# A change to a kernel

A Trainium2 kernel in raw Bass. Each change is traced through the code before it is run; then its result is given, and at the end why.

## The inputs

From the reference program:

~~~python
kernel_name = 'mk_perceiver_d2_seqx_r4_0e658d'
~~~

The reference program's inputs, by name, type and shape:

~~~text
x: float32 [16, 64, 256]
ctx_1024: float32 [16, 1024, 256]
mask_Bx1xSxS2_ik1: int32 [16, 1, 64, 1024]
L0_xattn_Wq: float32 [256, 256]
L0_xattn_bq: float32 [256]
L0_xattn_Wk: float32 [256, 256]
L0_xattn_bk: float32 [256]
L0_xattn_Wv: float32 [256, 256]
L0_xattn_bv: float32 [256]
L0_xattn_Wo: float32 [256, 256]
L0_xattn_bo: float32 [256]
L0_attn_w_qkv: float32 [768, 256]
L0_attn_wq_map: float32 [16, 16]
L0_attn_bq_map: float32 [16]
L0_attn_wk_map: float32 [16, 16]
L0_attn_bk_map: float32 [16]
L0_attn_w_out: float32 [256, 256]
L0_ffn_clip_x: float32 [1]
L0_ffn_clip_down: float32 [1]
L0_ffn_w_gate: float32 [704, 256]
L0_ffn_w_up: float32 [704, 256]
L0_ffn_w_down: float32 [256, 704]
L1_xattn_Wq: float32 [256, 256]
L1_xattn_bq: float32 [256]
L1_xattn_Wk: float32 [256, 256]
L1_xattn_bk: float32 [256]
L1_xattn_Wv: float32 [256, 256]
L1_xattn_bv: float32 [256]
L1_xattn_Wo: float32 [256, 256]
L1_xattn_bo: float32 [256]
L1_attn_Wq: float32 [16, 16, 16]
L1_attn_Wk: float32 [16, 16, 16]
L1_attn_Wv: float32 [16, 16, 16]
L1_attn_W_O: float32 [256, 256]
L1_ffn_w_gate: float32 [704, 256]
L1_ffn_w_up: float32 [704, 256]
L1_ffn_w_down: float32 [256, 704]
~~~

## The kernel

This version passes the check below. Parts that the changes do not touch are left out, as marked.

~~~python
from contextlib import ExitStack, contextmanager
import numpy as np
import concourse.bass as bass
from concourse import mybir
ALU = mybir.AluOpType
# ... lines 6 to 11 stand in the diff
B, S, D = 16, 64, 256
CTX = 1024
H, HD = 16, 16
FF = 704
FD = 2 * HD
TILES = B * S // P
KD = D // P
HPC = P // HD
IC = -(-FF // P)
I_LAST = FF - (IC - 1) * P
# ... lines 22 to 27 left out
ROUND = 1.5 * 2.0**23
PAIRS = H // 2
NCH = CTX // P
def constants():
    p = np.arange(P)
    ident = np.eye(P, dtype=np.float32)
    head_scale = ((p[:, None] // HD) == np.arange(HPC)[None, :]) * np.float32(HD**-0.5)
    feat_mask = ((p[:, None] // FD) % 2 == np.arange(2)[None, :]) * 1.0
    quad_scale = (((p[:, None] // HD) % 4) == np.arange(4)[None, :]) * np.float32(HD**-0.5)
    pair_ones = ((p[:, None] // S) == (np.arange(2 * HD)[None, :] // HD)) * 1.0
    key, query = p[:, None], p[None, :]
    causal = ((key // S) == (query // S)) & (key <= query)
    small = np.concatenate([head_scale, feat_mask, quad_scale, pair_ones], axis=1)
# ... lines 41 to 53 left out
def wait(eng, sem, count):
    if isinstance(count, int) and count <= 0:
        return
    eng.wait_ge(sem, count)
# ... lines 58 to 60 left out
    def sem(name):
        made.append(nc.alloc_semaphore(f"{prefix}_{name}"))
        return made[-1]
# ... lines 64 to 66 left out
class Core:
    def __init__(self, nc, ctx, dram):
        self.nc, self.dram = nc, dram
        def sb(name, shape, dt=F32):
            return ctx.enter_context(nc.sbuf_tensor(name, shape, dt))
        self.lat = sb("lat", [P, TILES, D])
        self.xnT = sb("xnT", [P, KD, B * S])
# ... lines 74 to 76 left out
        self.small = sb("small", [P, HPC + 2 + 4 + 2 * HD])
        self.causal_kq = sb("causal_kq", [P, P])
        self.causal_add = sb("causal_add", [P, P])
        self.head_scale = self.small[:, 0:HPC]
        self.feat_mask = self.small[:, HPC:HPC + 2]
        self.quad_scale = self.small[:, HPC + 2:HPC + 6]
        self.pair_ones = self.small[:, HPC + 6:HPC + 6 + 2 * HD]
        self.bank = ctx.enter_context(nc.psum_tensor("bank", [P, 8, 512], F32))
class LayerNorm:
    def __init__(self, core, sb, sem):
        self.core = core
# ... lines 88 to 93 left out
    def on_vector(self, dve):
# ... lines 95 to 104 left out
        step(dve.tensor_tensor(self.fix[:, :], self.rstd[:, :], self.rstd[:, :], ALU.mult))
        step(dve.tensor_tensor(self.fix[:, :], self.fix[:, :], self.var[:, :], ALU.mult))
        step(dve.tensor_scalar(self.fix[:, :], self.fix[:, :], -0.5, 1.5, ALU.mult, ALU.add))
        step(dve.tensor_tensor(self.rstd[:, :], self.rstd[:, :], self.fix[:, :], ALU.mult))
        for t in range(TILES):
            dve.tensor_scalar(self.xn[:, t, :], self.core.lat[:, t, :], self.mv[:, t, 0:1], self.rstd[:, t:t + 1],
                              ALU.subtract, ALU.mult).then_inc(self.xn_ready, 1)
    def on_scalar(self, act):
        act.wait_ge(self.var_ready, 1)
# ... lines 114 to 120 stand in the diff
        sem = ctx.enter_context(semaphores(nc, f"cq{layer}"))
        ln = LayerNorm(core, sb, sem)
        xn, xn_ready = ln.xn, ln.xn_ready
# ... lines 124 to 130 stand in the diff
            if first:
                sp.dma_start(core.lat[:, :, :], d["x"]).then_inc(x_loaded, 16)
                sp.dma_start(core.ident[:, :], d["c_ident"]).then_inc(const_loaded, 16)
                sp.dma_start(core.small[:, :], d["c_small"]).then_inc(const_loaded, 16)
                sp.dma_start(core.causal_kq[:, :], d["c_causal_kq"]).then_inc(const_loaded, 16)
# ... lines 136 to 141 stand in the diff
                dve.wait_ge(x_loaded, 16)
            ln.on_vector(dve)
            if first:
                dve.wait_ge(const_loaded, 64)
                dve.tensor_copy(core.ident_bf[:, :], core.ident[:, :]).then_inc(identb, 1)
                dve.memset(core.ones_row[:, :], 1.0).then_inc(identb, 1)
        @block.tensor
        def _(pe):
# ... lines 150 to 158 left out
            for half in range(2):
                pe.wait_ge(xnT_ready, 2 * (half + 1))
                for m in range(KD):
# ... lines 162 to 165 left out
                    mm.then_inc(q_ready, 1)
        @block.scalar
        def _(act):
            ln.on_scalar(act)
            for half in range(2):
                act.wait_ge(tr_ready, 4 * (half + 1))
                for k in range(KD):
                    nc.scalar.activation(core.xnT[:, k, half * 512:(half + 1) * 512],
                                         core.bank[:, 2 * half + k, :], ACT.Copy).then_inc(xnT_ready, 1)
            act.wait_ge(w_loaded, 32)
# ... lines 176 to 186 stand in the diff
        def sb(name, shape, dt=F32):
            return ctx.enter_context(nc.sbuf_tensor(f"ca{layer}_{name}", shape, dt))
        sem = ctx.enter_context(semaphores(nc, f"ca{layer}"))
# ... lines 190 to 198 stand in the diff
        row_sum = sb("row_sum", [P, 2, PAIRS])
        inv_sum = sb("inv_sum", [P, PAIRS])
        spread = sb("spread", [P, PAIRS, 2 * HD])
        inv_rows = sb("inv_rows", [P, KD, P])
        scaled = sb("scaled", [P, KD, P])
        if masked:
            mask_i = sb("mask_i", [P, 2, CTX], I32)
            mask_add = sb("mask_add", [P, 2, CTX])
            neg_logit = sb("neg_logit", [P, 2, CTX])
            zero, gate, pool_gate = sb("zero", [P, 1]), sb("gate", [P, 2]), sb("pool_gate", [P, 2])
            zero_set = sem("zero_set")
# ... lines 210 to 222 stand in the diff
        spread_step, spread_ready = sem("spread_step"), sem("spread_ready")
        inv_ready = sem("inv_ready")
        inv_copied = sem("inv_copied")
        scaled_ready = sem("scaled_ready")
        out_taken = sem("out_taken")
        block = ctx.enter_context(nc.Block())
        def tiles(eng, body):
            body(0, False)
            with eng.Fori(1, TILES - 1) as t:
                body(t, False)
            body(TILES - 1, True)
        @block.sync
        def _(sp):
            sp.dma_start(wk[:, :, :], d[f"L{layer}_xattn_Wk"]).then_inc(w_loaded, 16)
# ... lines 237 to 272 stand in the diff
        @block.tensor
        def _(pe):
            def project(b, u, c, tt):
# ... lines 276 to 293 stand in the diff
                for x, (ready, taken) in enumerate(((trA_ready, trA_taken), (trB_ready, trB_taken))):
                    wait(pe, taken, g)
                    for n in range(4):
                        tr = pe.transpose(bank[:, TP + x, n * P:(n + 1) * P],
                                          prob[:, par, (4 * x + n) * P:(4 * x + n + 1) * P], core.ident[:, :])
                    tr.then_inc(ready, 1)
            def times_v(b, m, c):
# ... lines 301 to 306 stand in the diff
                    for j in range(4):
                        mm = pe.matmul(bank[32 * j:32 * j + 32, OB, m * P:(m + 1) * P],
                                       v[:, c, ch, m * P + 32 * j:m * P + 32 * j + 32], probT[:, m, ch, j, :],
                                       start=(ch == 0), stop=(ch == NCH - 1), tile_position=(0, 32 * j))
                mm.then_inc(pv_done, 1)
            def inverse_sums(b):
                pe.wait_ge(spread_ready, b + 1)
                for m in range(KD):
                    for j in range(4):
                        mm = pe.matmul(bank[32 * j:32 * j + 32, OB, (2 + m) * P:(3 + m) * P],
                                       spread[:, 4 * m + j, :], core.ident[:, :],
                                       start=True, stop=True, tile_position=(0, 32 * j))
                mm.then_inc(inv_ready, 1)
            def lagging(t, i):
                g = 2 * PAIRS * t + i
                if not (isinstance(g, int) and g == 0) and i <= 2 * PAIRS:
                    transposes(g - 1, (i + 1) % 2)
                if i % 4 == 1 and not (isinstance(g, int) and g == 1):
# ... lines 325 to 344 stand in the diff
                    lagging(t, i)
            pe.wait_ge(w_loaded, 64)
# ... lines 347 to 366 stand in the diff
                    wait(act, pv_done, 4 * t + i // 4 - 1)
                nc.scalar.activation(probT[:, (i // 4) % 2, 0:4, i % 4, :],
                                     bank[:, TP, :].rearrange("p (n q) -> p n q", q=P), ACT.Copy).then_inc(trA_taken, 1)
            def lagging(t, i):
# ... lines 371 to 377 stand in the diff
                    nc.scalar.activation(inv_rows[:, :, :], bank[:, OB, 2 * P:4 * P].rearrange(
                        "p (m q) -> p m q", m=KD), ACT.Copy).then_inc(inv_copied, 1)
            def body(t, last):
# ... lines 381 to 386 stand in the diff
                        wait(act, spread_ready, b - 1)
                    source = neg_logit[:, i % 2, :] if masked else \
                        bank[:, SC + 2 * (i % 2):SC + 2 * (i % 2) + 2, :].rearrange("p a n -> p (a n)")
# ... lines 390 to 407 stand in the diff
                dve.tensor_tensor(v[:, c, 2 * n:2 * n + 2, :], bank[:, PJ, :].rearrange("p (r d) -> p r d", r=2),
                                  bv[:, :].unsqueeze(1).broadcast_to([P, 2, D]), ALU.add).then_inc(proj_taken, 1)
            def take_transposes(t, i):
                dve.wait_ge(trB_ready, 2 * PAIRS * t + i + 1)
                if i % 4 == 0:
                    wait(dve, pv_done, 4 * t + i // 4 - 1)
                dve.tensor_copy(probT[:, (i // 4) % 2, 4:8, i % 4, :],
                                bank[:, TP + 1, :].rearrange("p (n q) -> p n q", q=P)).then_inc(trB_taken, 1)
            def lagging(t, i):
                g = 2 * PAIRS * t + i
                if not (isinstance(g, int) and g == 0) and i <= 2 * PAIRS:
                    take_transposes(t, i - 1)
                if i % PAIRS == 1 and not (isinstance(g, int) and g == 1):
                    b = 2 * t + i // PAIRS - 1
                    c = (i // PAIRS - 1) % 2
                    dve.wait_ge(exp_done, PAIRS * (b + 1))
                    wait(dve, inv_ready, b)
                    dve.reciprocal(inv_sum[:, :], row_sum[:, c, :]).then_inc(spread_step, 1)
                    dve.wait_ge(spread_step, b + 1)
# ... lines 427 to 432 stand in the diff
                                      inv_rows[:, :, :], ALU.mult).then_inc(scaled_ready, 1)
                    dve.wait_ge(scaled_ready, b + 1)
                    dve.tensor_tensor(attnT[:, :, bass.ds(S * b, S)], scaled[:, :, 0:S], scaled[:, :, S:2 * S],
                                      ALU.add).then_inc(out_taken, 1)
            def body(t, last):
                for i in range(2 * PAIRS):
                    c, p = i // PAIRS, i % PAIRS
                    b, g = 2 * t + c, 2 * PAIRS * t + i
                    if masked and p == 0:
                        dve.wait_ge(mask_ready, b + 1)
                    dve.wait_ge(scores_ready, g + 1)
                    wait(dve, exp_done, g - 1)
                    scores = bank[:, SC + 2 * (i % 2):SC + 2 * (i % 2) + 2, :].rearrange("p a n -> p (a n)")
                    if masked:
                        dve.memset(gate[:, i % 2:i % 2 + 1], 0.0)
                        dve.tensor_tensor_reduce(neg_logit[:, i % 2, :], scores, mask_add[:, c, :], -1.0, BIG,
                                                 ALU.add, ALU.min, neg_max[:, i % 2:i % 2 + 1]).then_inc(max_ready, 1)
# ... lines 450 to 462 stand in the diff
    with ExitStack() as ctx:
        def sb(name, shape, dt=F32):
            return ctx.enter_context(nc.sbuf_tensor(f"co{layer}_{name}", shape, dt))
        sem = ctx.enter_context(semaphores(nc, f"co{layer}"))
        wo, bo = sb("wo", [P, KD, D]), sb("bo", [P, D])
        w_loaded, bias_added, y_ready, y_taken = sem("w_loaded"), sem("bias_added"), sem("y_ready"), sem("y_taken")
        block = ctx.enter_context(nc.Block())
        @block.sync
        def _(sp):
            sp.dma_start(wo[:, :, :], d[f"L{layer}_xattn_Wo"]).then_inc(w_loaded, 16)
            sp.dma_start(bo[:, :], d[f"L{layer}_xattn_bo"].partition_broadcast(P)).then_inc(w_loaded, 16)
        @block.tensor
        def _(pe):
            pe.wait_ge(w_loaded, 32)
            for t in range(TILES):
                for k in range(KD):
                    mm = pe.matmul(core.bank[:, t, 0:D], core.attnT[:, k, t * P:(t + 1) * P], wo[:, k, :],
# ... lines 480 to 482 left out
        def _(pool):
            pool.wait_ge(w_loaded, 32)
            nc.gpsimd.tensor_tensor(core.lat[:, :, :], core.lat[:, :, :],
                                    bo[:, :].unsqueeze(1).broadcast_to([P, TILES, D]), ALU.add).then_inc(bias_added, 1)
# ... lines 487 to 493 left out
class HeadOutput:
    def __init__(self, core, sb, sem):
        self.core = core
# ... lines 497 to 524 left out
    def divide_on_vector(self, dve, t, bank_b, guard, cat_free):
# ... lines 526 to 532 left out
        dve.tensor_tensor(self.cat[:, t % 2, :].rearrange("p (h f) -> p h f", f=HD), o[:, :, 0:HD],
                          self.inv[:, t % 2, :].unsqueeze(2).broadcast_to([P, H, HD]),
                          ALU.mult).then_inc(self.cat_ready, 1)
def linear_attention(core):
    nc, d, bank = core.nc, core.dram, core.bank
    G = 2 * H
    with ExitStack() as ctx:
        def sb(name, shape, dt=F32):
            return ctx.enter_context(nc.sbuf_tensor(f"la_{name}", shape, dt))
        sem = ctx.enter_context(semaphores(nc, "la"))
# ... lines 543 to 546 left out
        zT = sb("zT", [P, 4, B * S])
        value = sb("value", [P, TILES, H, 2 * HD])
        pre = sb("pre", [P, 2, G, HD])
        top, low = sb("top", [P, 2, G]), sb("low", [P, 2, G])
# ... lines 551 to 570 left out
        block = ctx.enter_context(nc.Block())
# ... lines 572 to 581 left out
        def _(pool):
# ... lines 583 to 585 left out
            for t in range(TILES):
# ... lines 587 to 590 left out
                pool.tensor_tensor(dist[:, c, :, 1, :], low[:, c, :].unsqueeze(2).broadcast_to([P, G, HD]),
                                   pre[:, c, :, :], ALU.subtract).then_inc(dist_lo, 1)
# ... lines 593 to 595 left out
                pool.tensor_tensor(feat[:, c, :, :].rearrange("p g (s e) -> p (g s) e", e=HD),
                                   expd[:, c, :, :, :].rearrange("p g s e -> p (g s) e"),
                                   fsum[:, c, :].unsqueeze(2).broadcast_to([P, 2 * G, HD]),
                                   ALU.mult).then_inc(feat_ready, 1)
# ... lines 600 to 722 left out
        def _(dve):
            ln.on_vector(dve)
            dve.wait_ge(w_loaded, 96)
            def features(t):
# ... lines 727 to 733 left out
                dve.tensor_reduce(low[:, c, :], pre[:, c, :, :], AX.X, ALU.min).then_inc(ext_step, 1)
# ... lines 735 to 738 left out
                dve.tensor_tensor(dist[:, c, :, 0, :], pre[:, c, :, :],
                                  top[:, c, :].unsqueeze(2).broadcast_to([P, G, HD]),
                                  ALU.subtract).then_inc(dist_hi, 1)
# ... lines 742 to 752 left out
            for t in range(TILES + 1):
# ... lines 754 to 763 left out
                if t < TILES:
# ... lines 765 to 767 left out
                    dve.tensor_tensor(weight[:, c, :, :, :].rearrange("p j n q -> p (j n) q"),
                                      bank[:, 0:4, :].rearrange("p j (n q) -> p (j n) q", q=P),
                                      core.causal_kq[:, :].unsqueeze(1).broadcast_to([P, H, P]),
                                      ALU.mult).then_inc(weight_ready, 1)
# ... lines 772 to 775 left out
def int8_ffn(core):
    nc, d, bank = core.nc, core.dram, core.bank
    HALF = B * S // 2
    with ExitStack() as ctx:
        def sb(name, shape, dt=F32):
            return ctx.enter_context(nc.sbuf_tensor(f"qf_{name}", shape, dt))
        sem = ctx.enter_context(semaphores(nc, "qf"))
# ... lines 783 to 794 left out
        xiT = sb("xiT", [P, KD, B * S], BF16)
# ... lines 796 to 802 left out
        hid = sb("hid", [P, IC, B * S])
        h_mag = sb("h_mag", [P, 2 * IC])
        hi = sb("hi", [P, IC, B * S], BF16)
# ... lines 806 to 816 left out
        block = ctx.enter_context(nc.Block())
        rows = [P] * (IC - 1) + [I_LAST]
# ... lines 819 to 829 left out
        def weight_pieces():
            for x in range(2):
                for c in range(IC):
                    yield x, c, rows[c], x * IC + c
# ... lines 834 to 836 left out
        def _(dve):
# ... lines 838 to 851 left out
            dve.tensor_scalar(w_scale[:, :], w_mag[:, :], 1.0 / QMAX, None, ALU.mult).then_inc(w_step, 1)
# ... lines 853 to 855 left out
            for c in range(KD):
                dve.tensor_copy(down_wide[:, c, :], w_scale[:, 2 * IC + c:2 * IC + c + 1].broadcast_to([P, P]))\
                    .then_inc(wide_ready, 1)
            n = n + 2
            def activation_scale(x):
# ... lines 861 to 864 left out
                dve.scalar_tensor_tensor(a_scale[:, x:x + 1], bank[:, 7, P:P + 1], 1.0 / QMAX, sig[:, x:x + 1],
                                         ALU.mult, ALU.mult).then_inc(scale_step, 1)
# ... lines 867 to 870 left out
            for t in range(0, TILES, 2):
                dve.tensor_scalar(xr[:, t:t + 2, :], ln.xn[:, t:t + 2, :], a_inv[:, 0:1], ROUND, ALU.mult, ALU.add)\
# ... lines 873 to 877 left out
                dve.tensor_scalar(xi[:, t:t + 2, :], xr[:, t:t + 2, :], ROUND, None, ALU.subtract)\
                    .then_inc(xi_ready, 1)
            for x, c, r, col in weight_pieces():
                dve.tensor_scalar(w_raw[x][0:r, c, :], w_raw[x][0:r, c, :], w_inv[0:r, col:col + 1], ROUND,
                                  ALU.mult, ALU.add).then_inc(w_step, 1)
                n += 1
                dve.wait_ge(w_step, n)
                dve.tensor_scalar(w_int[x][0:r, c, :], w_raw[x][0:r, c, :], ROUND, None, ALU.subtract)\
                    .then_inc(w_ready, 1)
            dve.tensor_scalar(row_scale[:, :], w_scale[:, 0:2 * IC], a_scale[:, 0:1], None, ALU.mult)\
                .then_inc(scale_ready, 1)
            dve.wait_ge(scale_ready, 1)
            for n in range(2 * IC):
                half, c = n // IC, n % IC
                r = rows[c]
                dve.wait_ge(silu_ready, n + 1)
                h = hid[0:r, c, half * HALF:(half + 1) * HALF]
                dve.scalar_tensor_tensor(h, bank[0:r, 2 * (n % 3) + 1, :], row_scale[0:r, IC + c:IC + c + 1],
                                         gated[0:r, n % 2, :], ALU.mult, ALU.mult).then_inc(hid_ready, 1)
# ... lines 897 to 902 left out
            for t in range(TILES):
                for part, (r, cs) in enumerate(((P, slice(0, IC - 1)), (I_LAST, slice(IC - 1, IC)))):
                    h = hid[0:r, cs, t * P:(t + 1) * P]
                    dve.tensor_scalar(h, h, a_inv[0:r, 1:2], ROUND, ALU.mult, ALU.add).then_inc(hr_ready, 1)
                    dve.wait_ge(hr_ready, 4 * t + 2 * part + 1)
                    dve.tensor_scalar(h, h, ROUND + QMAX, ROUND - QMAX - 1, ALU.min, ALU.max).then_inc(hr_ready, 1)
            dve.wait_ge(ds_taken, 1)
            for t in range(TILES):
                dve.wait_ge(y_ready, t + 1)
                dve.tensor_tensor(prod[:, t % 2, :], bank[:, t % 4, 0:D], down_scale[:, :], ALU.mult)\
                    .then_inc(prod_ready, 1)
                dve.wait_ge(prod_ready, t + 1)
                dve.scalar_tensor_tensor(core.lat[:, t, :], prod[:, t % 2, :], a_scale[:, 1:2], core.lat[:, t, :],
                                         ALU.mult, ALU.add).then_inc(y_taken, 1)
        @block.scalar
        def _(act):
# ... lines 919 to 925 left out
            for n in range(IC + 1):
                act.wait_ge(wt_ready, n + 1)
                b = bank[:, 4 + n % 2, 0:256].bitcast(BF16)
                if n < IC:
                    r = rows[n]
# ... lines 931 to 934 left out
                else:
                    for m in range(3):
# ... lines 937 to 939 left out
                        for x in range(2):
                            r = rows[2 * m + x]
# ... lines 942 to 945 left out
            for n in range(2 * IC):
                c = n % IC
                r = rows[c]
# ... lines 949 to 953 left out
            for t in range(TILES):
                act.wait_ge(hr_ready, 4 * (t + 1))
                act.activation(hi[:, 0:IC - 1, t * P:(t + 1) * P], hid[:, 0:IC - 1, t * P:(t + 1) * P], ACT.Copy,
                               bias=-ROUND).then_inc(hi_ready, 1)
                act.activation(hi[0:I_LAST, IC - 1, t * P:(t + 1) * P], hid[0:I_LAST, IC - 1, t * P:(t + 1) * P],
                               ACT.Copy, bias=-ROUND).then_inc(hi_ready, 1)
        @block.tensor
        def _(pe):
# ... lines 962 to 976 left out
            for n in range(IC + 3):
# ... lines 978 to 980 left out
                if n < IC:
                    r = rows[n]
# ... lines 983 to 988 left out
                else:
                    pe.wait_ge(w_ready, 2 * IC + KD)
                    for x in range(2):
                        c = 2 * (n - IC) + x
                        r = rows[c]
# ... lines 994 to 1005 left out
            for n in range(2 * IC):
                half, c = n // IC, n % IC
                r = rows[c]
# ... lines 1009 to 1016 left out
            for t in range(TILES):
# ... lines 1018 to 1020 left out
                for c in range(IC):
                    r = rows[c]
# ... lines 1023 to 1025 left out
def causal_attention(core):
    nc, d, bank = core.nc, core.dram, core.bank
    with ExitStack() as ctx:
        def sb(name, shape, dt=F32):
            return ctx.enter_context(nc.sbuf_tensor(f"sa_{name}", shape, dt))
        sem = ctx.enter_context(semaphores(nc, "sa"))
# ... lines 1032 to 1035 left out
        q4T = sb("q4T", [P, KD, 4, B * S])
        kT = sb("kT", [P, KD, B * S])
# ... lines 1038 to 1043 left out
        qk_ready, q_taken, k_taken = sem("qk_ready"), sem("q_taken"), sem("k_taken")
# ... lines 1045 to 1049 left out
        block = ctx.enter_context(nc.Block())
        BO, BB = 6, 7
        @block.sync
        def _(sp):
            for w, name in ((w_q, "Wq"), (w_k, "Wk"), (w_v, "Wv")):
                sp.dma_start(w[:, :, :], d[f"L1_attn_{name}"]).then_inc(w_loaded, 16)
            for c in range(2):
                sp.dma_start(w_o[c * S:(c + 1) * S, :, :], d["L1_attn_W_O"].rearrange("(u s) n -> s u n", s=S))\
# ... lines 1058 to 1064 left out
        def _(pe):
# ... lines 1066 to 1072 left out
            for n in range(8):
                half, m, w = n // 4, (n // 2) % 2, (w_q, w_k)[n % 2]
                pe.wait_ge(xnT_ready, 2 * (half + 1))
                if n >= 2:
                    pe.wait_ge(*((q_taken, 4 * (n // 2)), (k_taken, n // 2))[n % 2])
# ... lines 1078 to 1086 left out
            def scores(t):
                if t >= 1:
                    pe.wait_ge(logit_ready, t)
                for m in range(KD):
                    for r in range(2):
                        for s in range(4):
                            mm = pe.matmul(bank[:, 2 * m + r, s * P:(s + 1) * P],
                                           q4T[64 * r:64 * r + 64, m, s, t * P:(t + 1) * P],
                                           kT[64 * r:64 * r + 64, m, t * P:(t + 1) * P], start=True, stop=True)
                mm.then_inc(s_ready, 1)
            def output(t):
                ho.back_on_tensor(pe, t, BB)
                pe.wait_ge(ho.cat_ready, t + 1)
                for c in range(2):
                    rows = slice(c * S, (c + 1) * S)
                    scrambled = ho.cat[rows, t % 2, :].rearrange("s (r u) -> s u r", u=4)
                    for u in range(4):
                        mm = pe.matmul(bank[rows, BO, 0:D], scrambled[:, u, :], w_o[rows, u, :],
                                       start=(u == 0), stop=(u == 3), tile_position=(c * S, c * S))
                mm.then_inc(y_ready, 1)
            pe.wait_ge(q_taken, 16)
# ... lines 1108 to 1129 left out
        def _(act):
# ... lines 1131 to 1136 left out
            for n in range(4):
                half, m = n // 2, n % 2
                act.wait_ge(qk_ready, 2 * n + 1)
                for s in range(4):
                    act.activation(q4T[:, m, s, half * 512:(half + 1) * 512], bank[:, 4, :], ACT.Copy,
                                   scale=core.quad_scale[:, s:s + 1]).then_inc(q_taken, 1)
# ... lines 1143 to 1166 left out
        def _(dve):
            ln.on_vector(dve)
            for n in range(4):
                half, m = n // 2, n % 2
                dve.wait_ge(qk_ready, 2 * n + 2)
                dve.tensor_copy(kT[:, m, half * 512:(half + 1) * 512], bank[:, 5, :]).then_inc(k_taken, 1)
            def logits(t):
# ... lines 1174 to 1177 left out
                dve.tensor_tensor(logit[:, c, :, :], bank[:, 0:4, :].rearrange("p b (s q) -> p (b s) q", q=P),
                                  core.causal_add[:, :].unsqueeze(1).broadcast_to([P, H, P]),
# ... lines 1180 to 1183 left out
                dve.tensor_tensor(logit[:, c, :, :], logit[:, c, :, :],
                                  top[:, c, :].unsqueeze(2).broadcast_to([P, H, P]),
                                  ALU.subtract).then_inc(dist_ready, 1)
# ... lines 1187 to 1209 left out
def fp4_quantise(steps, x, blocks, mag, scale, inv, y, e):
# ... lines 1211 to 1213 left out
    steps(lambda v: v.tensor_scalar(scale, mag, 1.0 / 6.0, 1e-12, ALU.mult, ALU.max))
    steps(lambda v: v.reciprocal(inv, scale))
    steps(lambda v: v.tensor_tensor(xb, xb, inv.unsqueeze(2).broadcast_to(b), ALU.mult))
    steps(lambda v: v.tensor_scalar(e.bitcast(I32), x.bitcast(I32), 0x7F800000, None, ALU.bitwise_and))
    steps(lambda v: v.tensor_scalar(e, e, 1.0, 1.5 * 2.0**22, ALU.max, ALU.mult))
    steps(lambda v: v.scalar_tensor_tensor(y, x, 1.0 - 2.0**-24, e, ALU.mult, ALU.add))
    steps(lambda v: v.tensor_tensor(y, y, e, ALU.subtract))
    steps(lambda v: v.tensor_tensor(yb, yb, scale.unsqueeze(2).broadcast_to(b), ALU.mult))
def fp4_ffn(core, out):
    nc, d, bank = core.nc, core.dram, core.bank
    HF = FF // 2
    with ExitStack() as ctx:
        def sb(name, shape, dt=F32):
            return ctx.enter_context(nc.sbuf_tensor(f"ff_{name}", shape, dt))
        sem = ctx.enter_context(semaphores(nc, "ff"))
# ... lines 1229 to 1249 left out
        block = ctx.enter_context(nc.Block())
        rows = [P] * (IC - 1) + [I_LAST]
# ... lines 1252 to 1269 left out
        def _(dve):
# ... lines 1271 to 1283 left out
            for x in range(3):
                N = w_raw[x].shape[1] * w_raw[x].shape[2] // HD
# ... lines 1286 to 1292 left out
            for t in range(TILES):
                dve.wait_ge(silu_ready, t + 1)
                dve.wait_ge(u_ready, t + 1)
                dve.tensor_tensor(hid[:, t % 2, :].rearrange("p (a n) -> p a n", a=2), bank[:, 2:4, 0:HF],
                                  gated[:, t % 2, :].rearrange("p (a n) -> p a n", a=2), ALU.mult)\
# ... lines 1298 to 1308 left out
        def _(act):
# ... lines 1310 to 1315 left out
            for n in range(IC):
                r = rows[n]
# ... lines 1318 to 1322 left out
            for n in range(3):
                act.wait_ge(wt_ready, IC + n + 1)
                for x in range(2):
                    r = rows[2 * n + x]
# ... lines 1327 to 1345 left out
        def _(pe):
# ... lines 1347 to 1353 left out
            for n in range(IC):
                r = rows[n]
# ... lines 1356 to 1364 left out
            for n in range(3):
                pe.wait_ge(wt_taken, 2 * (IC + n - 1))
                for x in range(2):
                    c = 2 * n + x
                    for k in range(KD):
                        tr = pe.transpose(bank[0:rows[c], 4 + n % 2, x * D + k * P:x * D + (k + 1) * P],
                                          wq[2][:, k, c * P:c * P + rows[c]], core.ident[:, :])
# ... lines 1372 to 1374 left out
            def down(t):
# ... lines 1376 to 1378 left out
                for c in range(IC):
                    tr = pe.transpose(bank[0:rows[c], 5 + c // 4, (c % 4) * P:(c % 4 + 1) * P],
                                      hq[:, t % 2, c * P:c * P + rows[c]], core.ident[:, :])
# ... lines 1382 to 1386 left out
                for c in range(IC):
                    mm = pe.matmul(bank[:, 7, 0:D], hqT[0:rows[c], c, :], wdT[0:rows[c], c, :],
# ... lines 1389 to 1402 left out
def store(core, out):
    nc = core.nc
    with ExitStack() as ctx:
        stored = ctx.enter_context(semaphores(nc, "st"))("stored")
        block = ctx.enter_context(nc.Block())
        @block.sync
        def _(sp):
            sp.dma_start(out, core.lat[:, :, :]).then_inc(stored, 16)
            sp.wait_ge(stored, 16)
# ... lines 1412 to 1418 stand in the diff
        cross_output(core, layer)
def perceiver(nc, dram, out):
    with ExitStack() as ctx:
        core = Core(nc, ctx, dram)
        stages = [lambda: cross(core, 0), lambda: linear_attention(core), lambda: int8_ffn(core),
                  lambda: cross(core, 1), lambda: causal_attention(core), lambda: fp4_ffn(core, out)]
# ... lines 1425 to 1428 left out
def feature_major(w):
    return np.ascontiguousarray(np.asarray(w).T.reshape(-1, P, w.shape[0]).transpose(1, 0, 2))
# ... lines 1431 to 1435 left out
def layout(inputs):
# ... lines 1437 to 1439 left out
    out["ctxT"] = np.ascontiguousarray(a["ctx_1024"].transpose(0, 2, 1).reshape(B, KD, P, CTX).transpose(0, 2, 1, 3))
    out["mask"] = np.ascontiguousarray(a["mask_Bx1xSxS2_ik1"].reshape(B, S, CTX))
    out["L0_attn_w_qkv"] = feature_major(a["L0_attn_w_qkv"])
    out["L0_attn_w_out"] = feature_major(a["L0_attn_w_out"])
    for w in ("q", "k"):
        out[f"L0_attn_w{w}_map"] = block_diagonal([a[f"L0_attn_w{w}_map"].T] * HPC)
        out[f"L0_attn_b{w}_map"] = np.tile(a[f"L0_attn_b{w}_map"], H)
    for w in ("Wq", "Wk", "Wv"):
        heads = a[f"L1_attn_{w}"]
        out[f"L1_attn_{w}"] = np.stack([block_diagonal(heads[m * HPC:(m + 1) * HPC]) for m in range(KD)], axis=1)
# ... lines 1450 to 1454 left out
    for layer in range(2):
        for w in ("Wq", "Wk", "Wv", "Wo"):
            out[f"L{layer}_xattn_{w}"] = feature_major(a[f"L{layer}_xattn_{w}"])
        for b in ("bq", "bk"):
            out[f"L{layer}_xattn_{b}"] = np.ascontiguousarray(a[f"L{layer}_xattn_{b}"].reshape(KD, P).T)
        for b in ("bv", "bo"):
            out[f"L{layer}_xattn_{b}"] = a[f"L{layer}_xattn_{b}"]
    return out
def kernel(**inputs):
# ... lines 1464 to 1468 left out
    for name, a in arrays.items():
        feed[f"in_{name}"] = a
        dram[name] = nc.dram_tensor(f"in_{name}", a.shape, mybir.dt.from_np(a.dtype), kind="ExternalInput").ap()
# ... lines 1472 to 1475 left out
    return np.ascontiguousarray(y.transpose(1, 0, 2).reshape(B, S, D))
~~~

## The check

Each version is built for the chip and then run in the instruction-level simulator with its race detector on. The run must end, and the outputs must be finite and agree with the reference within bounds. A version can fail by a data race, a semaphore race, a deadlock, NaN or inf, wrong values, a read of memory that it has not written, or a refusal by the build. The simulator fills memory that was never written with NaN and refuses most reads of bytes that still belong to an earlier tile.

## Change 1, to the kernel above

~~~diff
--- before.py
+++ after.py
@@ -6,6 +6,7 @@
 ACT = mybir.ActivationFunctionType
 AX = mybir.AxisListType
 F32 = mybir.dt.float32
+F32R = mybir.dt.float32r
 BF16 = mybir.dt.bfloat16
 I32 = mybir.dt.int32
 P = 128
@@ -114,7 +115,7 @@
         act.activation(self.std[:, :], self.var[:, :], ACT.Sqrt).then_inc(self.std_ready, 1)
 def cross_queries(core, layer, first):
     nc, d = core.nc, core.dram
-    qT = core.qT
+    q4 = core.q4
     with ExitStack() as ctx:
         def sb(name, shape, dt=F32):
             return ctx.enter_context(nc.sbuf_tensor(f"cq{layer}_{name}", shape, dt))
@@ -124,7 +125,7 @@
         wq, bq = sb("wq", [P, KD, D]), sb("bq", [P, KD])
         x_loaded, const_loaded, w_loaded = sem("x_loaded"), sem("const_loaded"), sem("w_loaded")
         tr_ready, xnT_ready = sem("tr_ready"), sem("xnT_ready")
-        q_ready, qT_ready, identb = sem("q_ready"), sem("qT_ready"), sem("identb")
+        q_ready, q_taken, q_doubled, identb = sem("q_ready"), sem("q_taken"), sem("q_doubled"), sem("identb")
         block = ctx.enter_context(nc.Block())
         @block.sync
         def _(sp):
@@ -136,6 +137,11 @@
                 sp.dma_start(core.causal_add[:, :], d["c_causal_add_qk"]).then_inc(const_loaded, 16)
             sp.dma_start(wq[:, :, :], d[f"L{layer}_xattn_Wq"]).then_inc(w_loaded, 16)
             sp.dma_start(bq[:, :], d[f"L{layer}_xattn_bq"]).then_inc(w_loaded, 16)
+            sp.wait_ge(q_taken, 8)
+            for r in range(2):
+                sp.dma_start(q4[(1 - r) * S:(2 - r) * S, :, r, :], q4[r * S:(r + 1) * S, :, r, :])\
+                    .then_inc(q_doubled, 16)
+            sp.wait_ge(q_doubled, 32)
         @block.vector
         def _(dve):
             if first:
@@ -176,11 +182,14 @@
             for half in range(2):
                 for m in range(KD):
                     act.wait_ge(q_ready, 2 * half + m + 1)
-                    nc.scalar.activation(qT[:, m, half * 512:(half + 1) * 512], core.bank[:, 4 + 2 * half + m, :],
-                                         ACT.Identity, bias=bq[:, m:m + 1]).then_inc(qT_ready, 1)
+                    for r in range(2):
+                        rows = slice(r * S, (r + 1) * S)
+                        act.activation(q4[rows, m, r, half * 512:(half + 1) * 512],
+                                       core.bank[rows, 4 + 2 * half + m, :],
+                                       ACT.Identity, bias=bq[rows, m:m + 1]).then_inc(q_taken, 1)
 def cross_attention(core, layer, masked):
     nc, d = core.nc, core.dram
-    qT, attnT = core.qT, core.attnT
+    q4, attnT = core.q4, core.attnT
     bank = core.bank
     SC, TP, PJ, OB = 0, 4, 6, 7
     with ExitStack() as ctx:
@@ -190,9 +199,12 @@
         wk, wv = sb("wk", [P, KD, D]), sb("wv", [P, KD, D])
         bk, bv = sb("bk", [P, KD]), sb("bv", [P, D])
         ctxT = sb("ctxT", [P, 2, KD, CTX])
-        kT = sb("kT", [P, 2, KD, CTX])
+        k4 = sb("k4", [P, 2, KD, 2, CTX], F32R)
+        k_full, k_low = sb("k_full", [P, 2, 512]), sb("k_low", [P, 2, 512], F32R)
         v = sb("v", [P, 2, NCH, D])
-        qz = sb("qz", [P, 2, KD, HPC, S])
+        q_high = sb("q_high", [P, 2, KD, 2, 4, S], F32R)
+        q_low = sb("q_low", [P, 2, KD, 2, 4, S], F32R)
+        q_full = sb("q_full", [P, KD, 2, 4, S])
         prob = sb("prob", [P, 2, CTX])
         probT = sb("probT", [P, 2, NCH, 4, P])
         neg_max = sb("neg_max", [P, 2])
@@ -210,13 +222,17 @@
         w_loaded = sem("w_loaded")
         ctx_loaded = [sem("ctx_loaded0"), sem("ctx_loaded1")]
         mask_loaded = [sem("mask_loaded0"), sem("mask_loaded1")]
-        qz_ready = sem("qz_ready")
+        q_parts = sem("q_parts")
+        q_ready = sem("q_ready")
         mask_ready = sem("mask_ready")
         scores_ready = sem("scores_ready")
         max_ready = sem("max_ready")
         exp_done = sem("exp_done")
         proj_ready = sem("proj_ready")
         proj_taken = sem("proj_taken")
+        k_high_ready = sem("k_high_ready")
+        k_low_ready = sem("k_low_ready")
+        k_moved = [sem("k_moved0"), sem("k_moved1")]
         trA_ready, trB_ready = sem("trA_ready"), sem("trB_ready")
         trA_taken, trB_taken = sem("trA_taken"), sem("trB_taken")
         pv_done = sem("pv_done")
@@ -237,36 +253,77 @@
             sp.dma_start(wv[:, :, :], d[f"L{layer}_xattn_Wv"]).then_inc(w_loaded, 16)
             sp.dma_start(bk[:, :], d[f"L{layer}_xattn_bk"]).then_inc(w_loaded, 16)
             sp.dma_start(bv[:, :], d[f"L{layer}_xattn_bv"].partition_broadcast(P)).then_inc(w_loaded, 16)
+            def load(b, t, c):
+                sp.dma_start(ctxT[:, c, :, :], d["ctxT"][bass.ds(b, 1), :, :, :].rearrange(
+                    "a p k s -> p (a k) s")).then_inc(ctx_loaded[c], 16)
+                if masked:
+                    wait(sp, mask_ready, b - 1)
+                    for r in range(2):
+                        sp.dma_start(mask_i[r * S:(r + 1) * S, c, :], d["mask"][bass.ds(b, 1), :, :].rearrange(
+                            "a q s -> (a q) s")).then_inc(mask_loaded[c], 16)
+            def move_low(b, c):
+                for n in range(4):
+                    m, half = n // 2, n % 2
+                    sp.wait_ge(k_low_ready, 8 * b + 2 * (n + 1))
+                    for r in range(2):
+                        sp.dma_start(k4[(1 - r) * S:(2 - r) * S, c, m, r, half * 512:(half + 1) * 512].bitcast(F32),
+                                     k_low[r * S:(r + 1) * S, n % 2, :].bitcast(F32)).then_inc(k_moved[n % 2], 16)
             def body(t, last):
                 for c in range(2):
                     b = 2 * t + c
-                    wait(sp, proj_taken, PAIRS * (b - 1))
-                    sp.dma_start(ctxT[:, c, :, :], d["ctxT"][bass.ds(b, 1), :, :, :].rearrange(
-                        "a p k s -> p (a k) s")).then_inc(ctx_loaded[c], 16)
-                    if masked:
-                        wait(sp, mask_ready, b - 1)
-                        for r in range(2):
-                            sp.dma_start(mask_i[r * S:(r + 1) * S, c, :], d["mask"][bass.ds(b, 1), :, :].rearrange(
-                                "a q s -> (a q) s")).then_inc(mask_loaded[c], 16)
+                    if not last:
+                        sp.wait_ge(proj_taken, PAIRS * (b + 1))
+                        load(b + 2, t + 1, c)
+                    if not (last and c == 1):
+                        move_low(b + 1, 1 - c)
+            for c in range(2):
+                load(c, 0, c)
+            move_low(0, 0)
             tiles(sp, body)
         @block.gpsimd
         def _(pool):
+            def split_k(b, u, c):
+                m, half = u // 2, u % 2
+                pool.wait_ge(k_high_ready, 8 * b + 2 * (u + 1))
+                wait(pool, k_moved[u % 2], 64 * b + 32 * (u // 2))
+                for r in range(2):
+                    rows = slice(r * S, (r + 1) * S)
+                    wait(pool, k_low_ready, 8 * b + 2 * u + r)
+                    pool.tensor_tensor(k_low[rows, u % 2, :], k_full[rows, u % 2, :],
+                                       k4[rows, c, m, r, half * 512:(half + 1) * 512].bitcast(F32),
+                                       ALU.subtract).then_inc(k_low_ready, 1)
             def body(t, last):
                 for c in range(2):
                     b = 2 * t + c
                     wait(pool, scores_ready, PAIRS * (b - 1))
-                    for m in range(KD):
-                        q = qT[:, m, bass.ds(S * b, S)].unsqueeze(1).broadcast_to([P, HPC, S])
-                        s = core.head_scale.unsqueeze(2).broadcast_to([P, HPC, S])
-                        ins = nc.gpsimd.tensor_tensor(qz[:, c, m, :, :], q, s, ALU.mult)
-                    ins.then_inc(qz_ready, 1)
+                    wait(pool, q_ready, b)
+                    pool.wait_ge(k_low_ready, 8 * (b + 1))
+                    shape = [P, KD * 2, 4, S]
+                    q = q4[:, :, :, bass.ds(S * b, S)].rearrange("p m r q -> p (m r) q").unsqueeze(2)\
+                        .broadcast_to(shape)
+                    s = core.quad_scale.unsqueeze(1).unsqueeze(3).broadcast_to(shape)
+                    flat = "p m r h q -> p (m r) h q"
+                    full = q_full[:, :, :, :, :].rearrange(flat)
+                    high = q_high[:, c, :, :, :, :].rearrange(flat)
+                    low = q_low[:, c, :, :, :, :].rearrange(flat)
+                    pool.tensor_tensor(full, q, s, ALU.mult).then_inc(q_parts, 1)
+                    pool.tensor_tensor(high, q, s, ALU.mult).then_inc(q_parts, 1)
+                    pool.wait_ge(q_parts, 2 * (b + 1))
+                    pool.tensor_tensor(low, full, high.bitcast(F32), ALU.subtract).then_inc(q_ready, 1)
                     if masked:
                         pool.wait_ge(mask_loaded[c], 32 * (t + 1))
                         wait(pool, max_ready, PAIRS * (b - 1))
                         pool.tensor_tensor(pool_gate[:, c:c + 1], zero[:, :], zero[:, :], ALU.add)
                         nc.gpsimd.tensor_scalar(mask_add[:, c, :], mask_i[:, c, :], NEG, None,
                                                 ALU.mult).then_inc(mask_ready, 1)
+                    if not (last and c == 1):
+                        pool.wait_ge(mask_ready if masked else q_ready, b + 1)
+                        for u in range(4):
+                            split_k(b + 1, u, 1 - c)
+            for u in range(4):
+                split_k(0, u, 0)
             if masked:
+                pool.wait_ge(k_low_ready, 8)
                 pool.memset(zero[:, :], 0.0).then_inc(zero_set, 1)
                 pool.wait_ge(zero_set, 1)
             tiles(pool, body)
@@ -276,18 +333,17 @@
                 if u == 0:
                     pe.wait_ge(ctx_loaded[c], 16 * (tt + 1))
                 wait(pe, proj_taken, PAIRS * b + u)
-                n = u // 2
-                if u % 2 == 0:
-                    m, half = n // 2, n % 2
+                if u < 4:
+                    m, half = u // 2, u % 2
                     for k in range(KD):
                         mm = pe.matmul(bank[:, PJ, :], wk[:, k, m * P:(m + 1) * P],
                                        ctxT[:, c, k, half * 512:(half + 1) * 512], start=(k == 0), stop=(k == KD - 1))
                 else:
                     for r in range(2):
+                        ch = 2 * (u - 4) + r
                         for k in range(KD):
-                            mm = pe.matmul(bank[:, PJ, r * D:(r + 1) * D],
-                                           ctxT[:, c, k, (2 * n + r) * P:(2 * n + r + 1) * P], wv[:, k, :],
-                                           start=(k == 0), stop=(k == KD - 1))
+                            mm = pe.matmul(bank[:, PJ, r * D:(r + 1) * D], ctxT[:, c, k, ch * P:(ch + 1) * P],
+                                           wv[:, k, :], start=(k == 0), stop=(k == KD - 1))
                 mm.then_inc(proj_ready, 1)
             def transposes(g, par):
                 pe.wait_ge(exp_done, g + 1)
@@ -301,6 +357,7 @@
                 n = 2 * b + m
                 pe.wait_ge(trA_taken, 4 * (n + 1))
                 pe.wait_ge(trB_taken, 4 * (n + 1))
+                pe.wait_ge(proj_taken, PAIRS * (b + 1))
                 if m == 0:
                     wait(pe, out_taken, b)
                 for ch in range(NCH):
@@ -325,20 +382,23 @@
                     n = (i // 4 - 1) % 4
                     b = 2 * t + (i // 4 - 1) // 2
                     times_v(b, n % 2, n // 2)
-                    if n % 2 == 1:
-                        inverse_sums(b)
+                if i % PAIRS == 2 and not (isinstance(g, int) and g == 2):
+                    inverse_sums(2 * t + i // PAIRS - 1)
             def body(t, last):
                 for i in range(2 * PAIRS):
                     c, p = i // PAIRS, i % PAIRS
-                    m, j = p // 4, p % 4
+                    m, r, j = p // 4, (p % 4) // 2, p % 2
                     b, g = 2 * t + c, 2 * PAIRS * t + i
                     if p == 0:
-                        pe.wait_ge(qz_ready, b + 1)
-                        pe.wait_ge(proj_taken, PAIRS * (b + 1))
+                        pe.wait_ge(q_ready, b + 1)
+                        for moved in k_moved:
+                            pe.wait_ge(moved, 64 * (b + 1))
                     wait(pe, max_ready if masked else exp_done, g - 1)
                     for half in range(2):
-                        mm = pe.matmul(bank[:, SC + 2 * (i % 2) + half, :], qz[:, c, m, 2 * j:2 * j + 2, :],
-                                       kT[:, c, m, half * 512:(half + 1) * 512], start=True, stop=True)
+                        for part in (q_high, q_low):
+                            mm = pe.matmul(bank[:, SC + 2 * (i % 2) + half, :], part[:, c, m, r, 2 * j:2 * j + 2, :],
+                                           k4[:, c, m, r, half * 512:(half + 1) * 512],
+                                           start=(part is q_high), stop=(part is q_low))
                     mm.then_inc(scores_ready, 1)
                     if not (last and c == 1):
                         project(b + 1, p, 1 - c, t + c)
@@ -347,20 +407,15 @@
             for u in range(PAIRS):
                 project(0, u, 0, 0)
             tiles(pe, body)
-            for i in (2 * PAIRS, 2 * PAIRS + 1):
+            for i in range(2 * PAIRS, 2 * PAIRS + 4):
                 lagging(TILES - 1, i)
-        def taken_units(b, u, last, c, own, take):
-            if u % 2 == own and not (last and c == 1):
-                take(b + 1, u, 1 - c)
         @block.scalar
         def _(act):
-            def take_k(b, u, c):
-                n = u // 2
+            def take_k(b, u):
                 act.wait_ge(proj_ready, PAIRS * b + u + 1)
-                if u == 0:
-                    wait(act, scores_ready, PAIRS * (b - 1))
-                nc.scalar.activation(kT[:, c, n // 2, (n % 2) * 512:(n % 2 + 1) * 512], bank[:, PJ, :],
-                                     ACT.Identity, bias=bk[:, n // 2:n // 2 + 1]).then_inc(proj_taken, 1)
+                wait(act, k_low_ready, 8 * b + 2 * (u - 1))
+                act.activation(k_full[:, u % 2, :], bank[:, PJ, :], ACT.Identity,
+                               bias=bk[:, u // 2:u // 2 + 1]).then_inc(proj_taken, 1)
             def take_transposes(t, i):
                 act.wait_ge(trA_ready, 2 * PAIRS * t + i + 1)
                 if i % 4 == 0:
@@ -371,7 +426,7 @@
                 g = 2 * PAIRS * t + i
                 if not (isinstance(g, int) and g == 0) and i <= 2 * PAIRS:
                     take_transposes(t, i - 1)
-                if i % PAIRS == 1 and not (isinstance(g, int) and g == 1):
+                if i % PAIRS == 3 and not (isinstance(g, int) and g == 3):
                     b = 2 * t + i // PAIRS - 1
                     act.wait_ge(inv_ready, b + 1)
                     wait(act, scaled_ready, b)
@@ -381,6 +436,8 @@
                 for i in range(2 * PAIRS):
                     c, p = i // PAIRS, i % PAIRS
                     b, g = 2 * t + c, 2 * PAIRS * t + i
+                    if p < 4 and not (last and c == 1):
+                        take_k(b + 1, p)
                     act.wait_ge(max_ready, g + 1)
                     wait(act, trB_ready, g - 1)
                     if p == 0:
@@ -390,18 +447,26 @@
                     nc.scalar.activation(prob[:, i % 2, :], source, ACT.Exp, bias=neg_max[:, i % 2:i % 2 + 1],
                                          scale=-1.0 if masked else 1.0,
                                          accum_out=row_sum[:, c, p:p + 1]).then_inc(exp_done, 1)
-                    taken_units(b, p, last, c, 0, take_k)
                     lagging(t, i)
             act.wait_ge(w_loaded, 64)
-            for u in range(0, PAIRS, 2):
-                take_k(0, u, 0)
+            for u in range(4):
+                take_k(0, u)
             tiles(act, body)
-            for i in (2 * PAIRS, 2 * PAIRS + 1):
+            for i in range(2 * PAIRS, 2 * PAIRS + 4):
                 lagging(TILES - 1, i)
         @block.vector
         def _(dve):
+            def take_k(b, u, c):
+                m, half = u // 2, u % 2
+                dve.wait_ge(proj_taken, PAIRS * b + u + 1)
+                if u == 0:
+                    wait(dve, scores_ready, PAIRS * (b - 1))
+                for r in range(2):
+                    rows = slice(r * S, (r + 1) * S)
+                    dve.tensor_copy(k4[rows, c, m, r, half * 512:(half + 1) * 512],
+                                    k_full[rows, u % 2, :]).then_inc(k_high_ready, 1)
             def take_v(b, u, c):
-                n = u // 2
+                n = u - 4
                 dve.wait_ge(proj_ready, PAIRS * b + u + 1)
                 if n == 0:
                     wait(dve, pv_done, 2 * (b - 1))
@@ -427,6 +492,8 @@
                     dve.tensor_tensor(spread[:, :, :], core.pair_ones.unsqueeze(1).broadcast_to([P, PAIRS, 2 * HD]),
                                       inv_sum[:, :].unsqueeze(2).broadcast_to([P, PAIRS, 2 * HD]),
                                       ALU.mult).then_inc(spread_ready, 1)
+                if i % PAIRS == 3 and not (isinstance(g, int) and g == 3):
+                    b = 2 * t + i // PAIRS - 1
                     dve.wait_ge(inv_copied, b + 1)
                     dve.wait_ge(pv_done, 2 * (b + 1))
                     dve.tensor_tensor(scaled[:, :, :], bank[:, OB, 0:2 * P].rearrange("p (m q) -> p m q", m=KD),
@@ -450,13 +517,14 @@
                     else:
                         dve.tensor_reduce(neg_max[:, i % 2:i % 2 + 1], scores, AX.X, ALU.max,
                                           negate=True).then_inc(max_ready, 1)
-                    taken_units(b, p, last, c, 1, take_v)
+                    if not (last and c == 1):
+                        (take_k if p < 4 else take_v)(b + 1, p, 1 - c)
                     lagging(t, i)
             dve.wait_ge(w_loaded, 64)
-            for u in range(1, PAIRS, 2):
-                take_v(0, u, 0)
+            for u in range(PAIRS):
+                (take_k if u < 4 else take_v)(0, u, 0)
             tiles(dve, body)
-            for i in (2 * PAIRS, 2 * PAIRS + 1):
+            for i in range(2 * PAIRS, 2 * PAIRS + 4):
                 lagging(TILES - 1, i)
 def cross_output(core, layer):
     nc, d = core.nc, core.dram
@@ -1412,7 +1480,7 @@
 STAGES = 6
 def cross(core, layer):
     with ExitStack() as ctx:
-        core.qT = ctx.enter_context(core.nc.sbuf_tensor(f"qT{layer}", [P, KD, B * S], F32))
+        core.q4 = ctx.enter_context(core.nc.sbuf_tensor(f"q4_{layer}", [P, KD, 2, B * S], F32))
         core.attnT = ctx.enter_context(core.nc.sbuf_tensor(f"attnT{layer}", [P, KD, B * S], F32))
         cross_queries(core, layer, layer == 0)
         cross_attention(core, layer, layer == 0)
~~~

### Trace

1. The hunks in order.
 - `F32R` is added.
 - `cross_queries` writes `q4[P,2,2,1024]` in row halves on ACT (`q_taken`). SP doubles the halves by DMA (`q_doubled`).
 - New buffers are `k4`, `k_full`, `k_low`, `q_high`, `q_low` and `q_full`. New semaphores are `q_parts`, `q_ready`, `k_high_ready`, `k_low_ready` and `k_moved[2]`.
 - SP splits into `load` and `move_low`.
 - Pool gains `split_k` and a three-instruction query split.
 - PE `project` takes K units 0–3, then V units 4–7. `times_v` gains a `proj_taken` wait. `inverse_sums` moves to `i % PAIRS == 2`. Scores become two accumulating matmuls.
 - ACT `take_k` fills `k_full`. Its inverse copy moves to step 3.
 - DVE gains `take_k`. Its scaling moves to step 3.
 - The tails run `i` = 16..19. `cross` allocates `q4`.

2. Query doubling. ACT issues 2 halves × 2 m × 2 r = 8 increments, matching `sp.wait_ge(q_taken, 8)`. For r=0 the DMA copies rows 0–63 of plane 0 to rows 64–127 of plane 0; r=1 is the mirror. Every byte of `q4` is therefore written. `sp.wait_ge(q_doubled, 32)` counts two full completions before the block ends.

3. Is the contraction right? `k4[..., r, :]` has the high part on rows r and the low part on the other rows, while `q4` has the same queries on both. `quad_scale` uses `(p // HD) % 4`, identical on both halves. Pair p=5 gives m=1, r=0, j=1, so the plane's heads are 2,3 and the overall heads 10,11 = 2p, 2p+1. With `q_high` and `q_low` both applied, all four cross products are summed. `start=(part is q_high)`, `stop=(part is q_low)` form one closed group per bank.

4. Space in masked layer 0, in bytes per partition.
 - Core: lat 8192, xnT 8192, small 184, two causal tiles 1024. Lines 74–76 are unseen; ident 512, a bf16 copy 256 and a ones row of about 512 are the names in use. That is about 18872.
 - q4 16384 and attnT 8192: running 43448.
 - Weights and biases 5128, ctxT 16384, k4 32768, k_full and k_low 8192, v 16384, query parts 20480, prob 8192, probT 32768, neg_max, row_sum and inv_sum 104, spread, inv_rows and scaled 3072, mask buffers 24576, gates 20: 168068.
 - Total 211516, against the roughly 208 KiB (212992) that the Trainium skill's SBUF page leaves usable. About 1.4 KiB remains, more than padding of a few small tiles takes. It fits narrowly, subject to the unseen declarations.

5. `k_full` reuse. ACT for (b,u) waits `k_low_ready` ≥ 8b+2(u-1). At b=0, u=2 this is 2, so both splits of unit 0 are done. Those splits waited `k_high_ready` ≥ 2, so DVE has also read the slot. At b=1, u=0 it is 6, covering unit 2, the last user of slot 0. Both readers precede the overwrite.

6. `k_low` reuse and `k_moved`. Each n adds 2×16=32 to `k_moved[n%2]`, thus 64 per batch. Pool at b=0, u=2 waits 32. At b=1, u=0 it waits 64, and at b=1, u=2 it waits 96. Can increments of different n mix? SP issues n=2 after `k_low_ready` ≥ 6, and Pool reaches 6 only after seeing `k_moved[0]` ≥ 32. The DMAs of n=0 have landed by then, so no partial count can stand in for another.

7. `k4` reuse. DVE at u=0 waits `scores_ready` ≥ 8(b-1), the last score of batch b-2 on the same slot. The low DMA comes after `k_low_ready`, hence after that DVE wait. PE waits both `k_moved` at 64(b+1), and that chain also covers the high copies. DMA moves bitcast float32 on both sides, so the Trainium skill's rule that casting needs GpSimd does not bite SP here.

8. Pool query split. `wait(pool, q_ready, b)` orders `q_full` reuse, and `pool.wait_ge(q_parts, 2 * (b + 1))` orders `full` and `high` before `low`. `q_high[c]` is reused after `scores_ready` 8(b-1). The operands have three free dimensions ([4,4,64] after `(m r)`), the limit of a three-pattern tensor_tensor. The Q7 cores work on their own partitions, and each dependent pair still has a wait.

9. Does the removed score-time `proj_taken` wait expose v? `times_v` now has `pe.wait_ge(proj_taken, PAIRS * (b + 1))`. Writing v for b+1 still waits `pv_done` 2b, met by `times_v` at step 1.

10. `proj_taken` is shared by ACT and DVE. PE issues unit u only at 8b+u, so increments are serial. ACT makes counts 1–4 and DVE 5–8, in both prologue and body.

11. Deadlock at b=0. SP passes `proj_taken` 8, loads batch 2, then waits `mask_ready` ≥ 1. Pool supplies that after its prologue splits, whose `k_moved` 32 comes from SP's earlier `move_low(0, 0)`. SP then serves batch 1. ACT at p=2 needs `k_low_ready` 10, from `split_k(1,0)`, which needs DVE's unit 0 at p=0. ACT at p=3 needs 12, from DVE's p=1. Each need points to an earlier step. In a middle batch, `load(b+2)` waits `mask_ready` ≥ b+1, raised before Pool enters `split_k(b+1)`, so no cycle forms. At the last tile, c=0 moves batch 15, and c=1 does nothing on SP, Pool and `project` alike.

12. The shifted lag. DVE spreads at step 1, PE inverts at 2, and ACT copies then DVE scales at 3. `times_v(b, 0)` at step 5 waits `out_taken` b, so bank 7 is idle by then. In the tail, i=17 gives batch 15, i=18 gives `inverse_sums(15)`, and i=19 scales. The guards `g == 2` and `g == 3` skip only the first empty trip. ACT's `inv_rows` rewrite still waits `scaled_ready`.

13. Operands of the score matmul. `q_high`, `q_low` and the high half of `k4` are written as float32r. The low half is moved bytewise from `k_low`, itself written as float32r, so the values are rounded already. Whether a builder check sees the float32 view of that DMA as an unrounded producer, the Trainium skill does not say.

14. Weighing. No step gives a certain fault. The riskiest new access is the `k_low` DMA into `k4`, closed by `pe.wait_ge(moved, 64 * (b + 1))` and Pool's `k_moved` wait. The remaining doubts are the narrow SBUF margin and the float32r view of the DMA, both build matters. The version should pass.

Verdict before the run: it passes the check (chance of passing: 77 in 100).

### Result

The version passed the check.

## Why change 1 passed

A near version failed with a data race:

~~~text
RaceCondition: Serialization hazard (Pool instruction with Q7 core 0 reading SBUF partitions 64-79 then Pool instruction with Q7 core 4 reading SBUF partitions 64-79): the earlier instruction is Pool instruction #14 and engine Pool is only synchronized with Pool instructions through #10 when the current instruction issues; two Q7 cores both reading, or both writing, the same 16 SBUF partitions at the same time can corrupt data and hang the Pool engine (seen on trn2 hardware). Make the Pool engine wait for the earlier instruction's completion before it issues the current one.
Earlier instruction:
[cut]
~~~

From that version to this one (the hunks that bear on the fault; 9 others are left out):

~~~diff
--- before.py
+++ after.py
@@ -291,4 +289,5 @@
                 for r in range(2):
                     rows = slice(r * S, (r + 1) * S)
+                    wait(pool, k_low_ready, 8 * b + 2 * u + r)
                     pool.tensor_tensor(k_low[rows, u % 2, :], k_full[rows, u % 2, :],
                                        k4[rows, c, m, r, half * 512:(half + 1) * 512].bitcast(F32),
@@ -299,4 +298,5 @@
                     wait(pool, scores_ready, PAIRS * (b - 1))
                     wait(pool, q_ready, b)
+                    pool.wait_ge(k_low_ready, 8 * (b + 1))
                     shape = [P, KD * 2, 4, S]
                     q = q4[:, :, :, bass.ds(S * b, S)].rearrange("p m r q -> p (m r) q").unsqueeze(2)\
@@ -318,11 +318,13 @@
                                                 ALU.mult).then_inc(mask_ready, 1)
                     if not (last and c == 1):
+                        pool.wait_ge(mask_ready if masked else q_ready, b + 1)
                         for u in range(4):
                             split_k(b + 1, u, 1 - c)
+            for u in range(4):
+                split_k(0, u, 0)
             if masked:
+                pool.wait_ge(k_low_ready, 8)
                 pool.memset(zero[:, :], 0.0).then_inc(zero_set, 1)
                 pool.wait_ge(zero_set, 1)
-            for u in range(4):
-                split_k(0, u, 0)
             tiles(pool, body)
         @block.tensor
~~~

The likeliest place to break was Pool. `split_k` with r=1 starts at partition 64, so Q7 core 0 serves 64–79. The query split starts at partition 0, so core 4 serves them. Pool's program order does not hold the cores together.

`pool.wait_ge(k_low_ready, 8 * (b + 1))`, ahead of `full`, waits for all eight subtractions of that batch.

The near version lacked that line. Its message fits the prologue's last subtraction, `split_k(0, 3, 0)` r=1, as #14, and `full` as the later reader (likely; the second is not named). If the eight subtractions are #7–#14, #10 is unit 1's r=1. That is what `k_moved[1]` ≥ 32 proves at unit 3, since SP moves n=1 only after `k_low_ready` ≥ 4.

The same hunks guard the other changes between start 0 and start 64. `pool.wait_ge(mask_ready if masked else q_ready, b + 1)` stands before the next `split_k`, and `pool.wait_ge(k_low_ready, 8)` before the memset. `wait(pool, k_low_ready, 8 * b + 2 * u + r)` serialises the subtractions. What each of these three does alone was not run.

The rule that two cores may not both read, or both write, the same 16 partitions at once comes from the message. The skill's GPSIMD page supplies that consecutive Pool instructions are no barrier between cores.

On a chip. No chip run of this version is shown, and a pass in the simulator leaves that open.

The trace in hindsight. The forecast was right, but the Pool core hazard was not analysed. Step 8 is false in "The Q7 cores work on their own partitions": core 0 serves 64–79 in the r=1 subtraction, core 4 in `full`. It closed without the `k_low_ready` wait that protects the pair.

Step 11 is false in "c=1 does nothing on SP, Pool": Pool still forms `full`, `high` and `low` for batch 15, and the mask when masked; only `split_k` is skipped.

Steps 5, 6 and 7 carried the rest, with buffer reuse counts that hold. Step 4's sum, 211516 bytes, recounts but rests on left-out declarations. The pass settles the space and float32r doubts of steps 4 and 13 for the build and simulator only.

To carry over. When Pool instructions on a partition slice starting at 64 are mixed with full-height ones, recount which Q7 core serves each 16 partitions, and look for a completion wait at every change of start partition, even between two reads.
